# Router top-two selection split over two blocks: ten token tiles handled at the end of the mLSTM block, interleaved with the last logit bias adds

A Trainium2 kernel in raw Bass, reviewed for correctness before it was run.

## The reference

~~~python
import numpy as np
import jax
import jax.numpy as jnp
def _softmax(x, axis=-1):
    return jax.nn.softmax(x, axis=axis)
def _gelu(x):
    return jax.nn.gelu(x, approximate=True)
def _silu(x):
    return jax.nn.silu(x)
def _sigmoid(x):
    return jax.nn.sigmoid(x)
def _layernorm(x, axis=-1, eps=1e-05):
    m = jnp.mean(x, axis=axis, keepdims=True)
    v = jnp.var(x, axis=axis, keepdims=True)
    return (x - m) / jnp.sqrt(v + eps)
def _scatter_add(tgt, idx, src, axis=0):
    return tgt.at[idx].add(src)
def _segment_sum(src, seg, n):
    return jax.ops.segment_sum(src, seg, n)
kernel_name = 'mk_decoder_preln_d1_seqx_r4_4d487b'
def setup_inputs(seed: int=0):
    np.random.seed(seed)
    _w = jnp.asarray
    def _rec_inputs():
        import jax
        import jax.numpy as jnp
        _rk = jax.random.key(seed)
        x = -0.0003929 + 0.9999 * jax.random.normal(jax.random.fold_in(_rk, 1), (8, 256, 256), jnp.float32)
        _lenS = 256 - jax.random.randint(jax.random.fold_in(_rk, 7), (8,), 0, max(1, 256 // 4) + 1, jnp.int32)
        _lenS2 = 256 - jax.random.randint(jax.random.fold_in(_rk, 8), (8,), 0, max(1, 256 // 4) + 1, jnp.int32)
        _ctx_1024P = jax.random.normal(jax.random.fold_in(_rk, 11), (8, 16, 256), jnp.float32)
        _ctx_1024c = jax.random.dirichlet(jax.random.fold_in(_rk, 511), 0.3 * jnp.ones((16,), jnp.float32), (8, 256))
        _ctx_1024t = jnp.einsum('bsk,bkd->bsd', _ctx_1024c, _ctx_1024P)
        _ctx_1024t = _ctx_1024t * jax.lax.rsqrt(jnp.mean(jnp.square(_ctx_1024t)) + 1e-12) * 0.953939
        ctx_1024 = 2.81802e-05 + 1.00001 * (_ctx_1024t + 0.3 * jax.random.normal(jax.random.fold_in(_rk, 611), (8, 256, 256), jnp.float32))
        itok_SxS2_0_2016 = jax.random.randint(jax.random.fold_in(_rk, 12), (256, 256), 0, 2017, jnp.int32)
        return (x, ctx_1024, itok_SxS2_0_2016)
    x, ctx_1024, itok_SxS2_0_2016 = _rec_inputs()
    def _L0_attn_setup():
        import jax, jax.numpy as jnp
        import numpy as np
        H = 16
        key = jax.random.key(seed)
        ks = jax.random.split(key, 7)
        B, L, D, d = (1, 256, 256, 256 // H)
        s = 0.02
        return {'x': jax.random.normal(ks[0], (B, L, D), jnp.float32), 'Wq': jax.random.normal(ks[1], (D, D), jnp.float32) * s, 'Wk': jax.random.normal(ks[2], (D, D), jnp.float32) * s, 'Wv': jax.random.normal(ks[3], (D, D), jnp.float32) * s, 'Wo': jax.random.normal(ks[4], (D, D), jnp.float32) * s, 'gw': jax.random.normal(ks[5], (1, d), jnp.float32) * s, 'sw': jax.random.normal(ks[6], (1, d), jnp.float32) * s}
    _L0_attn_all = _L0_attn_setup()
    _L0_attn_in = {k: v for k, v in _L0_attn_all.items() if k in ('Wq', 'Wk', 'Wv', 'Wo', 'gw', 'sw')}
    del _L0_attn_all
    def _L0_xattn_setup():
        import jax, jax.numpy as jnp
        import numpy as np
        B, S, DIM, NH = (64, 64, 256, 8)
        DH = DIM // NH
        EPS = 1e-06
        LN_EPS = 1e-05
        def _make_hops(n):
            hops = np.zeros((n, n), dtype=np.int64)
            cur = 1
            for i in range(n):
                for j in range(i + 1, n):
                    hops[i, j] = cur
                    hops[j, i] = cur
                    cur += 1
            return (hops, cur)
        def _mlstm_forward(q, k, v, igate_w, igate_b, fgate_w, fgate_b, rpe, ln_w, ln_b, hops):
            Bq, Sq, _ = q.shape
            pos_emb = rpe[hops]
            gate_in = jnp.concatenate([q, k, v], axis=-1)
            ig = gate_in @ igate_w.T + igate_b
            fg = gate_in @ fgate_w.T + fgate_b
            ig = jnp.transpose(ig, (0, 2, 1))
            fg = jnp.transpose(fg, (0, 2, 1))
            qh = q.reshape(Bq, Sq, NH, DH).transpose(0, 2, 1, 3)
            kh = k.reshape(Bq, Sq, NH, DH).transpose(0, 2, 1, 3)
            vh = v.reshape(Bq, Sq, NH, DH).transpose(0, 2, 1, 3)
            log_f = jax.nn.log_sigmoid(fg)
            csum = jnp.cumsum(log_f, axis=-1)
            csum = jnp.concatenate([jnp.zeros((Bq, NH, 1), csum.dtype), csum], axis=-1)
            lfm = csum[:, :, :, None] - csum[:, :, None, :]
            ltr = jnp.tril(jnp.ones((Sq, Sq), dtype=bool))
            log_fg_matrix = jnp.where(ltr, lfm[:, :, 1:, 1:], -jnp.inf)
            log_D = log_fg_matrix + ig[:, :, None, :]
            max_log_D = jnp.max(log_D, axis=-1, keepdims=True)
            D = jnp.exp(log_D - max_log_D)
            k_scaled = kh / np.sqrt(DH).astype(np.float32)
            pe = pos_emb.reshape(Sq, Sq, NH, DH)
            k_hop = jnp.einsum('bhvc,vmhc->bhvm', qh, pe)
            qk = jnp.einsum('bhsd,bhtd->bhst', qh, k_scaled)
            C = (qk + k_hop) * D
            normalizer = jnp.maximum(jnp.abs(jnp.sum(C, axis=-1, keepdims=True)), jnp.exp(-max_log_D))
            Cn = C / (normalizer + EPS)
            h = Cn @ vh
            mu = jnp.mean(h, axis=-1, keepdims=True)
            var = jnp.mean(jnp.square(h - mu), axis=-1, keepdims=True)
            hn = (h - mu) / jnp.sqrt(var + LN_EPS)
            w = (1.0 + ln_w).reshape(NH, DH)
            b = ln_b.reshape(NH, DH)
            hn = hn * w[None, :, None, :] + b[None, :, None, :]
            return hn.transpose(0, 2, 1, 3).reshape(Bq, Sq, DIM)
        key = jax.random.key(seed)
        ks = jax.random.split(key, 8)
        hops_np, curnum = _make_hops(S)
        return {'q': jax.random.normal(ks[0], (B, S, DIM), dtype=jnp.float32), 'k': jax.random.normal(ks[1], (B, S, DIM), dtype=jnp.float32), 'v': jax.random.normal(ks[2], (B, S, DIM), dtype=jnp.float32), 'igate_w': jax.random.normal(ks[3], (NH, 3 * DIM), dtype=jnp.float32) * 0.02, 'igate_b': jax.random.normal(ks[4], (NH,), dtype=jnp.float32) * 0.1, 'fgate_w': jax.random.normal(ks[5], (NH, 3 * DIM), dtype=jnp.float32) * 0.02, 'fgate_b': jnp.linspace(3.0, 6.0, NH, dtype=jnp.float32), 'rpe': jax.random.normal(ks[6], (curnum, DIM), dtype=jnp.float32) * 0.02, 'ln_w': jax.random.normal(ks[7], (DIM,), dtype=jnp.float32) * 0.1, 'ln_b': jnp.zeros((DIM,), dtype=jnp.float32), 'hops': jnp.asarray(hops_np)}
    _L0_xattn_all = _L0_xattn_setup()
    _L0_xattn_in = {k: v for k, v in _L0_xattn_all.items() if k in ('igate_w', 'igate_b', 'fgate_w', 'fgate_b', 'rpe', 'ln_w', 'ln_b')}
    del _L0_xattn_all
    def _L0_ffn_setup():
        import jax, jax.numpy as jnp
        import numpy as np
        B, L, D, I, E, K = (2, 512, 256, 1024, 8, 2)
        LN_EPS = 1e-05
        def _layernorm(x, g, b):
            m = jnp.mean(x, axis=-1, keepdims=True)
            v = jnp.mean(jnp.square(x - m), axis=-1, keepdims=True)
            return (x - m) * jax.lax.rsqrt(v + LN_EPS) * g + b
        key = jax.random.key(seed)
        ks = jax.random.split(key, 4)
        return {'hidden_states': jax.random.normal(ks[0], (B, L, D), dtype=jnp.float32), 'rn_g': jnp.ones((D,), jnp.float32), 'rn_b': jnp.zeros((D,), jnp.float32), 'router_w': jax.random.normal(ks[1], (E, D), jnp.float32) * 0.02, 'router_b': jnp.zeros((E,), jnp.float32), 'ln_g': jnp.ones((E, D), jnp.float32), 'ln_b': jnp.zeros((E, D), jnp.float32), 'w1': jax.random.normal(ks[2], (E, D, I), jnp.float32) * 0.02, 'b1': jnp.zeros((E, I), jnp.float32), 'w2': jax.random.normal(ks[3], (E, I, D), jnp.float32) * 0.02, 'b2': jnp.zeros((E, D), jnp.float32)}
    _L0_ffn_all = _L0_ffn_setup()
    _L0_ffn_in = {k: v for k, v in _L0_ffn_all.items() if k in ('rn_g', 'rn_b', 'router_w', 'router_b', 'ln_g', 'ln_b', 'w1', 'b1', 'w2', 'b2')}
    del _L0_ffn_all
    return {'x': x, 'ctx_1024': ctx_1024, 'itok_SxS2_0_2016': itok_SxS2_0_2016, 'L0_attn_Wq': _L0_attn_in['Wq'], 'L0_attn_Wk': _L0_attn_in['Wk'], 'L0_attn_Wv': _L0_attn_in['Wv'], 'L0_attn_Wo': _L0_attn_in['Wo'], 'L0_attn_gw': _L0_attn_in['gw'], 'L0_attn_sw': _L0_attn_in['sw'], 'L0_xattn_igate_w': _L0_xattn_in['igate_w'], 'L0_xattn_igate_b': _L0_xattn_in['igate_b'], 'L0_xattn_fgate_w': _L0_xattn_in['fgate_w'], 'L0_xattn_fgate_b': _L0_xattn_in['fgate_b'], 'L0_xattn_rpe': _L0_xattn_in['rpe'], 'L0_xattn_ln_w': _L0_xattn_in['ln_w'], 'L0_xattn_ln_b': _L0_xattn_in['ln_b'], 'L0_ffn_rn_g': _L0_ffn_in['rn_g'], 'L0_ffn_rn_b': _L0_ffn_in['rn_b'], 'L0_ffn_router_w': _L0_ffn_in['router_w'], 'L0_ffn_router_b': _L0_ffn_in['router_b'], 'L0_ffn_ln_g': _L0_ffn_in['ln_g'], 'L0_ffn_ln_b': _L0_ffn_in['ln_b'], 'L0_ffn_w1': _L0_ffn_in['w1'], 'L0_ffn_b1': _L0_ffn_in['b1'], 'L0_ffn_w2': _L0_ffn_in['w2'], 'L0_ffn_b2': _L0_ffn_in['b2']}
def reference(x, ctx_1024, itok_SxS2_0_2016, L0_attn_Wq, L0_attn_Wk, L0_attn_Wv, L0_attn_Wo, L0_attn_gw, L0_attn_sw, L0_xattn_igate_w, L0_xattn_igate_b, L0_xattn_fgate_w, L0_xattn_fgate_b, L0_xattn_rpe, L0_xattn_ln_w, L0_xattn_ln_b, L0_ffn_rn_g, L0_ffn_rn_b, L0_ffn_router_w, L0_ffn_router_b, L0_ffn_ln_g, L0_ffn_ln_b, L0_ffn_w1, L0_ffn_b1, L0_ffn_w2, L0_ffn_b2):
    import jax
    import jax.numpy as jnp
    def _L0_attn_ref(x, Wq, Wk, Wv, Wo, gw, sw):
        import jax, jax.numpy as jnp
        import numpy as np
        H = 16
        B, L, D = x.shape
        d = D // H
        Q = (x @ Wq.T).reshape(B, L, H, d)
        K = (x @ Wk.T).reshape(B, L, H, d)
        V = (x @ Wv.T).reshape(B, L, H, d)
        KV = jnp.einsum('blhd,blhe->blhde', K, V)
        g = jax.nn.sigmoid(x.reshape(B, L, H, d) @ gw.T)
        g = jnp.clip(g, 1e-06, None)
        log_c = jnp.clip(jnp.cumsum(jnp.log(g), axis=1), -30.0, 30.0)
        Gc = (jnp.exp(log_c) + 1e-06)[..., None]
        R = jax.nn.silu(K @ sw.T)[..., None]
        S = jnp.cumsum(KV * R / Gc, axis=1) * Gc
        out = jnp.einsum('blhd,blhde->blhe', Q, S).reshape(B, L, D)
        return out @ Wo.T
    def _L0_xattn_ref(q, k, v, igate_w, igate_b, fgate_w, fgate_b, rpe, ln_w, ln_b, hops):
        import jax, jax.numpy as jnp
        import numpy as np
        B, S, DIM, NH = (64, 64, 256, 8)
        DH = DIM // NH
        EPS = 1e-06
        LN_EPS = 1e-05
        def _make_hops(n):
            hops = np.zeros((n, n), dtype=np.int64)
            cur = 1
            for i in range(n):
                for j in range(i + 1, n):
                    hops[i, j] = cur
                    hops[j, i] = cur
                    cur += 1
            return (hops, cur)
        def _mlstm_forward(q, k, v, igate_w, igate_b, fgate_w, fgate_b, rpe, ln_w, ln_b, hops):
            Bq, Sq, _ = q.shape
            pos_emb = rpe[hops]
            gate_in = jnp.concatenate([q, k, v], axis=-1)
            ig = gate_in @ igate_w.T + igate_b
            fg = gate_in @ fgate_w.T + fgate_b
            ig = jnp.transpose(ig, (0, 2, 1))
            fg = jnp.transpose(fg, (0, 2, 1))
            qh = q.reshape(Bq, Sq, NH, DH).transpose(0, 2, 1, 3)
            kh = k.reshape(Bq, Sq, NH, DH).transpose(0, 2, 1, 3)
            vh = v.reshape(Bq, Sq, NH, DH).transpose(0, 2, 1, 3)
            log_f = jax.nn.log_sigmoid(fg)
            csum = jnp.cumsum(log_f, axis=-1)
            csum = jnp.concatenate([jnp.zeros((Bq, NH, 1), csum.dtype), csum], axis=-1)
            lfm = csum[:, :, :, None] - csum[:, :, None, :]
            ltr = jnp.tril(jnp.ones((Sq, Sq), dtype=bool))
            log_fg_matrix = jnp.where(ltr, lfm[:, :, 1:, 1:], -jnp.inf)
            log_D = log_fg_matrix + ig[:, :, None, :]
            max_log_D = jnp.max(log_D, axis=-1, keepdims=True)
            D = jnp.exp(log_D - max_log_D)
            k_scaled = kh / np.sqrt(DH).astype(np.float32)
            pe = pos_emb.reshape(Sq, Sq, NH, DH)
            k_hop = jnp.einsum('bhvc,vmhc->bhvm', qh, pe)
            qk = jnp.einsum('bhsd,bhtd->bhst', qh, k_scaled)
            C = (qk + k_hop) * D
            normalizer = jnp.maximum(jnp.abs(jnp.sum(C, axis=-1, keepdims=True)), jnp.exp(-max_log_D))
            Cn = C / (normalizer + EPS)
            h = Cn @ vh
            mu = jnp.mean(h, axis=-1, keepdims=True)
            var = jnp.mean(jnp.square(h - mu), axis=-1, keepdims=True)
            hn = (h - mu) / jnp.sqrt(var + LN_EPS)
            w = (1.0 + ln_w).reshape(NH, DH)
            b = ln_b.reshape(NH, DH)
            hn = hn * w[None, :, None, :] + b[None, :, None, :]
            return hn.transpose(0, 2, 1, 3).reshape(Bq, Sq, DIM)
        return _mlstm_forward(q, k, v, igate_w, igate_b, fgate_w, fgate_b, rpe, ln_w, ln_b, hops)
    def _L0_ffn_ref(hidden_states, rn_g, rn_b, router_w, router_b, ln_g, ln_b, w1, b1, w2, b2):
        import jax, jax.numpy as jnp
        import numpy as np
        B, L, D, I, E, K = (2, 512, 256, 1024, 8, 2)
        LN_EPS = 1e-05
        def _layernorm(x, g, b):
            m = jnp.mean(x, axis=-1, keepdims=True)
            v = jnp.mean(jnp.square(x - m), axis=-1, keepdims=True)
            return (x - m) * jax.lax.rsqrt(v + LN_EPS) * g + b
        normed = _layernorm(hidden_states, rn_g, rn_b)
        logits = (jnp.einsum('bld,ed->ble', normed, router_w) + router_b).astype(jnp.float32)
        top_w, top_idx = jax.lax.top_k(logits, K)
        top_w = jax.nn.softmax(top_w, axis=-1).astype(hidden_states.dtype)
        onehot = jax.nn.one_hot(top_idx, E, dtype=top_w.dtype)
        combine = jnp.einsum('blke,blk->ble', onehot, top_w)
        out = jnp.zeros_like(hidden_states)
        for e in range(E):
            h = _layernorm(hidden_states, ln_g[e], ln_b[e])
            h = jax.nn.gelu(jnp.einsum('bld,di->bli', h, w1[e]) + b1[e], approximate=False)
            h = jnp.einsum('bli,id->bld', h, w2[e]) + b2[e]
            out = out + combine[..., e:e + 1] * h
        return out
    x = x + _L0_attn_ref(_layernorm(x, axis=-1), L0_attn_Wq, L0_attn_Wk, L0_attn_Wv, L0_attn_Wo, L0_attn_gw, L0_attn_sw)
    x = x + _L0_xattn_ref(_layernorm(x, axis=-1), ctx_1024, ctx_1024, L0_xattn_igate_w, L0_xattn_igate_b, L0_xattn_fgate_w, L0_xattn_fgate_b, L0_xattn_rpe, L0_xattn_ln_w, L0_xattn_ln_b, itok_SxS2_0_2016)
    x = x + _L0_ffn_ref(_layernorm(x, axis=-1), L0_ffn_rn_g, L0_ffn_rn_b, L0_ffn_router_w, L0_ffn_router_b, L0_ffn_ln_g, L0_ffn_ln_b, L0_ffn_w1, L0_ffn_b1, L0_ffn_w2, L0_ffn_b2)
    return x
_drawn_inputs = setup_inputs
def setup_inputs(seed=0):
    import zlib
    import numpy as np
    out = dict(_drawn_inputs(seed))
    spreads = {'L0_xattn_ln_b': (0.0, 0.1),
     'L0_ffn_rn_g': (1.0, 0.2),
     'L0_ffn_rn_b': (0.0, 0.1),
     'L0_ffn_router_b': (0.0, 0.1),
     'L0_ffn_ln_g': (1.0, 0.2),
     'L0_ffn_ln_b': (0.0, 0.1),
     'L0_ffn_b1': (0.0, 0.1),
     'L0_ffn_b2': (0.0, 0.1)}
    factors = {}
    for name, (base, spread) in spreads.items():
        noise = np.random.default_rng([zlib.crc32(name.encode()), seed]).standard_normal(out[name].shape)
        drawn = base * np.exp(spread * noise) if base else spread * noise
        out[name] = jnp.asarray(drawn.astype(out[name].dtype))
    for name, factor in factors.items():
        out[name] = (out[name] * factor).astype(out[name].dtype)
    return out
~~~

## The kernel before

This version passed the check below.

Parts that the change does not touch are left out, as marked.

~~~python
from contextlib import ExitStack
import numpy as np
import concourse.bass as bass
from concourse import mybir
from concourse.bass import ds
F32 = mybir.dt.float32
I32 = mybir.dt.int32
ALU = mybir.AluOpType
ACT = mybir.ActivationFunctionType
AX = mybir.AxisListType.X
P = 128
B, S, D = 8, 256, 256
T = B * S // P
HA, DA = 16, 16
HX, DX = 8, 32
E, I = 8, 1024
KC = D // P
HC = HA // KC
XC = HX // KC
LN_EPS = 1e-5
MLSTM_EPS = 1e-6
C_ID, C_TRI, C_TRIREV, C_ONE, C_BLK = 0, 128, 256, 384, 512
C_HM16, C_HM32, C_IOTA = 640, 648, 652
C_TOK, C_CNT, C_TILE, C_RESET, C_PAR, C_CENT, C_PAD = 660, 692, 708, 748, 876, 878, 1006
C_POS, C_SLOT, C_W = 1007, 1135, 1174
NT = 2 * B * S // P + E * (P - 1) // P
NBLK = 257
GRP = 8
NBUF = 86
NPT, LAG = 4, 3
NTURNED = 6
GG = 2
LEAD = 6
NMIX = P // GRP
U_W = 17536
NPETR, NLATE = 4, 8
NSPARE = NPETR + NLATE + 4
NKEPT = 14
NFULL = NBUF + NSPARE
NFIRST = NFULL + NKEPT
NGS = 20
PITCH = P + 1
KH_W = 2 * HX * B * PITCH
QP = 32
QL = 16
# ... lines 46 to 83 left out
def build(nc, x_d, ctx_d, ctxr_d, idx_d, cst_d, wqT_d, wkT_d, wvT_d, woT_d, wk_d, gw_d, sw_d, wg_d, gb_d,
          rpe_d, lnw_d, lnb_d, rng_d, rnb_d, rw_d, rb_d, lg_d, lb_d, w1_d, b1_d, w2_d, b2_d, out_d):
    ctx = ExitStack()
    with ctx:
# ... lines 88 to 90 left out
        def sem(name):
            h = stage[0].enter_context(nc.semaphore(name))
# ... lines 93 to 104 left out
        def sb(name, shape, dt=F32):
            return ctx.enter_context(nc.sbuf_tensor(name, shape, dt))
# ... lines 107 to 118 left out
        X = sb("X", [P, T, D])
        QT = sb("QT", [P, KC, B, S])
        G = sb("G", [P, NBUF * D])
        KH, RING = G[:, 0:64 * D], G[:, 64 * D:NBUF * D]
        E1 = sb("E1", [P, 1024])
        U = sb("U", [P, U_W])
        eps_ap = sb("eps", [P, 2])
        pad_v = sb("pad_v", [P, 8])
        PET = sb("PET", [P, NPT, 512])
        GT = sb("GT", [P, 2, 2, HX, B])
        hopi = sb("hopi", [P, NBLK], I32)
        EX = sb("EX", [P, 2, HX * B])
        AT = sb("AT", [P, 2, HX * B])
        pswide = ctx.enter_context(nc.psum_tensor("ps", [P, 8 * 512], F32))
# ... lines 133 to 135 left out
        z_dram = nc.dram_tensor("hidden_rows", [B * S + P, D], F32).ap()
# ... lines 137 to 194 left out
        sp_on = ctx.enter_context(nc.semaphore("sp_on"))
        gat = [ctx.enter_context(nc.semaphore(f"gathered{k}")) for k in range(NGS)]
        gat_late = [ctx.enter_context(nc.semaphore(f"gathered_late{k}")) for k in range(NLATE // GG)]
        turned = sem("turned")
        ld_lnb, x_fin, x_ld, x_st = sem("ld_lnb"), sem("x_fin"), sem("x_ld"), sem("x_st")
        kept_dram = nc.dram_tensor("tokens_kept", [NKEPT * P, D], F32).ap().rearrange("(t p) d -> p t d", p=P)
# ... lines 201 to 216 left out
        NU = 4
# ... lines 218 to 247 left out
        def tokens_sync(sp):
            sp.dma_start(hopi[:, :], idx_d).then_inc(ld_idx, 16)
            sp.dma_start(X[:, 0:4], x_d[0:2].rearrange("b (c p) d -> p (b c) d", p=P)).then_inc(ld_x, 16)
            sp.dma_start(cst[:, :], cst_d).then_inc(ld_cst, 16)
            sp.dma_start(gwc, gw_d).then_inc(ld_s, 16)
            sp.dma_start(swc, sw_d).then_inc(ld_s, 16)
# ... lines 254 to 266 left out
        def tokens_gpsimd(pool):
# ... lines 268 to 291 left out
            for b in range(-1, B + 1):
# ... lines 293 to 321 left out
                if old:
                    pool.wait_ge(xn2_r, b)
                    xt = X[:, 2 * b - 2:2 * b, :]
                    nc.gpsimd.tensor_tensor(xt, xt, lnbb.unsqueeze(1).to_broadcast([P, 2, D]), ALU.add).then_inc(x_fin, 1)
                if now:
                    gather_behind(av_d, NU * b + 4)
# ... lines 328 to 334 left out
        def tokens_tensor(pe):
# ... lines 336 to 342 left out
            def fold_weights():
# ... lines 344 to 350 left out
                pe.wait_ge(w_ready, 2)
            def turn(dst, src, done):
                for k in range(KC):
                    for c in range(2):
# ... lines 355 to 361 left out
            def context_turned(b):
                pe.wait_ge(cx_ld, 16 * (b + 1))
                pe.wait_ge(cl_r, min(b + 2, B))
                turn(bank(7, KC, S), cx, ct_full)
            def queries_turned(b):
                pe.wait_ge(xn2_r, b + 1)
                pe.wait_ge(gct_r, min(b + 2, B))
                turn(bank(6, KC, S), xn2, qt_full)
            def value(b, c):
# ... lines 371 to 469 left out
            def gates(b):
                pe.wait_ge(ct_r, b + 1)
                pe.wait_ge(qt_r, b + 1)
                pe.wait_ge(q_r, min(b + 3, B))
                if b == 0:
                    pe.wait_ge(w_ready, 3)
# ... lines 476 to 543 left out
        def tokens_scalar(act):
# ... lines 545 to 551 left out
            def inv_std(out, var, ready, n, done):
                act.wait_ge(ready, n)
                link(nc.scalar.activation(out, var, ACT.Ln, bias=eps_ap[:, 0:1]))
                nc.scalar.activation(out, out, ACT.Exp, scale=-0.5).then_inc(done, 1)
            def copy(out, src, full, n, done):
                act.wait_ge(full, n)
                nc.scalar.activation(out, src, ACT.Copy).then_inc(done, 1)
            def query(b):
                act.wait_ge(q_full, b + 1)
# ... lines 561 to 567 left out
            def key(b):
                if b >= 1:
                    act.wait_ge(s_full, 2 * b)
                copy(kT, bank(7, KC, S), k_full, b + 1, k_r)
            def plain(out, src):
                return nc.scalar.activation(out, src, ACT.Copy)
            def values(b, c):
# ... lines 575 to 639 left out
        def tokens_vector(dve):
# ... lines 641 to 685 left out
            def sigmoids(b):
# ... lines 687 to 689 left out
                link(nc.vector.reciprocal(eg[u], eg[u]))
                nc.vector.tensor_scalar(coef[u], eg[u][:, :, 0:HA], 1e-6, None, ALU.max).then_inc(g_r, 1)
            def gated_values(b):
                u = b % 2
# ... lines 694 to 715 left out
            def first_queries(j, b0, b1):
# ... lines 717 to 720 left out
                return ins
            def clamp(out, src, full, n, done):
                dve.wait_ge(full, n)
                nc.vector.tensor_scalar(out, src, -30.0, 30.0, ALU.max, ALU.min).then_inc(done, 1)
            for u, c in ((0, 1), (1, 0), (1, 1)):
                nc.vector.memset(v2[u][c], 0.0)
# ... lines 727 to 784 left out
        QA = U[:, KH_W // 2:KH_W // 2 + 2 * QP * 128].rearrange("p (k n j t h b) -> p k n j t h b", k=2, n=QP, j=KC, t=2, h=XC)
        QB = [a.rearrange("p (n j h b) -> p n j h b", n=QL, j=KC, h=XC) for a in (E1[:, :], U[:, KH_W:KH_W + 1024])]
        R = HX * B
# ... lines 788 to 790 left out
        m_dram = nc.dram_tensor("run_max", [R, S + P], F32).ap()[:, 0:S]
# ... lines 792 to 796 left out
        NPAIR = (NBLK + 1) // 2
        NGRP = (NBLK + GRP - 1) // GRP
        NPA, NPB = P // QP, (NBLK - P + QL - 1) // QL
        Q_CHAIN, Q_TURN, Q_FOUR = 9, 14, 24
        NAHEAD, TLEAD = LAG, 4
# ... lines 802 to 805 left out
        def turn_copy(copy, wait, q):
# ... lines 807 to 809 left out
            w = len(tiles(q)) * KC * P
            copy(PET[:, q % NPT, 0:w], bank(turn_bank(q), 512)[:, 0:w]).then_inc(pet_r[q % 2], 1)
        def mixed(g):
            o = 512 * (4 + 2 * (g % 2))
# ... lines 814 to 866 left out
        with nc.Block() as block:
# ... lines 868 to 877 left out
            def _(pool):
                tokens_gpsimd(pool)
                for n in range(NFIRST, NBLK):
                    evenly = (n - NFIRST) * (NPAIR - LEAD) // (NBLK - NFIRST) + 1
                    pool.wait_ge(turned, max(last_in(n) // 2 + 1, min(evenly, n // 2 - LEAD)))
                    gather(pool, n)
            @block.tensor
# ... lines 885 to 930 left out
            def _(act):
# ... lines 932 to 938 left out
                def second_piece(h):
# ... lines 940 to 942 left out
                    if h == XC - 1:
                        ins.then_inc(q_a, 1)
                def copy(out, src):
                    return nc.scalar.activation(out, src, ACT.Copy)
                def log_sigmoid():
# ... lines 948 to 954 left out
                for q in range(NAHEAD, NPAIR + LAG + 2):
# ... lines 956 to 968 left out
                    if q >= 4 + LAG and (q - LAG) % 4 == 0 and g < NGRP:
                        act.wait_ge(prod, min((g + 1) * GRP, NBLK + 1) // 2)
                        if g == 0:
                            act.wait_ge(x_fin, B)
                        if g < NMIX:
                            copy(mixed_out(g), mixed(g)[:, :, 1]).then_inc(side_cp, 1)
                        elif g % 2 == 0:
                            if g == NMIX:
                                copy(KHx[:, 0, :, P:P + 1], single(g)[:, :, 0:1])
                            w = min(GRP, NBLK - g * GRP)
                            copy(KHx[:, 1, :, g * GRP - P:g * GRP - P + w], single(g)[:, :, 0:w]).then_inc(kh_cp[g % 2], 1)
            @block.vector
            def _(dve):
                tokens_vector(dve)
                def query_piece(k):
                    query_free(dve.wait_ge, k)
                    for out, src in query_sides(k, 0):
                        n = out.shape[1]
                        ins = nc.vector.tensor_tensor(out, src.unsqueeze(2).to_broadcast([P, n, XC, B]),
                                                      hm32.unsqueeze(1).unsqueeze(3).to_broadcast([P, n, XC, B]), ALU.mult)
                    ins.then_inc(q_v, 1)
                def select(g):
                    dve.wait_ge(side_cp, g + 1)
                    for j in range(KC):
                        w = 1 if g == 0 else 0
                        n0 = g * GRP + w
                        ins = nc.vector.copy_predicated(mixed_out(g)[:, j, :, w:GRP],
                                                        tri.bitcast(I32)[:, n0 - 1:(g + 1) * GRP - 1].unsqueeze(1)
                                                        .to_broadcast([P, XC * B, GRP - w]),
                                                        mixed(g)[:, j, 0, :, w:GRP])
# ... lines 999 to 1001 left out
                for q in range(NAHEAD, NPAIR + LAG + 2):
# ... lines 1003 to 1009 left out
                    if q == Q_CHAIN:
                        dve.wait_ge(r_full, 1)
                        dve.wait_ge(r_ln, 1)
                        link(nc.vector.scalar_tensor_tensor(r_t, fg, 0.0, r_l, ALU.min, ALU.subtract))
                        link(nc.vector.tensor_tensor_scan(r_F, r_one, r_t, 0.0, ALU.mult, ALU.add))
                        link(nc.vector.tensor_tensor(r_a, ig, r_F, ALU.subtract))
                        nc.vector.tensor_tensor_scan(r_M, r_a, r_a, -3.0e38, ALU.max, ALU.max).then_inc(r_M_r, 1)
                        dve.wait_ge(r_M_r, 1)
                        nc.vector.tensor_tensor(r_ml, r_F, r_M, ALU.add)
                        nc.vector.tensor_copy(r_rev, r_a[:, S - 1:P - 1:-1]).then_inc(r_am, 1)
                    g = (q - 4 - LAG) // 4
                    if q >= 4 + LAG and (q - LAG) % 4 == 0 and g < NGRP:
                        if g < NMIX:
                            select(g)
                        elif g % 2 == 1:
                            dve.wait_ge(prod, min((g + 1) * GRP, NBLK + 1) // 2)
                            nc.vector.tensor_copy(KHx[:, 1, :, g * GRP - P:(g + 1) * GRP - P], single(g)).then_inc(kh_cp[g % 2], 1)
        cp = Carve(PET[:, :, :].rearrange("p a b -> p (a b)"), NPT * 512)
        NVX, NREP = DX + 1, 3
        v1 = [cp(2, HX, NVX) for _ in range(2)]
        lnwb = cp(D)
        rwT, rngc, rnbc, rbb = cp(KC, E), cp(KC), cp(KC), cp(E)
        kept = cp.at - (KC * E + 2 * KC + E)
        co = Carve(G, NBUF * D)
        ND = 8
        Dm = [co(XC, S + P) for _ in range(ND)]
        tt = [co(XC, S + P) for _ in range(2)]
        mx = [co(2, D) for _ in range(2)]
        assert co.at == 64 * D
        mk = [co(KC, S) for _ in range(2)]
        hs = [co(2, HX, NVX) for _ in range(2)]
        sq = co(2, HX, DX)
        hn = [co(2, HX, DX) for _ in range(2)]
        nrm, var, inv = [[co(2, HX) for _ in range(2)] for _ in range(3)]
        stage[0] = late
        m_ld, w_one, v1_one = sem("m_ld"), sem("m_w_one"), sem("m_v1_one")
        mx_ld, keys_full, mk_r, cent_full, v1_r = sems("m_mx_ld"), sem("m_keys_full"), sem("m_mk_r"), sem("m_cent_full"), sem("m_v1_r")
        nm_ld, far_add, D_r = sems("m_nm_ld", ND), sem("m_far_add"), sem("m_D_r")
        s_full, add_r, c_r, pv_full = sem("m_s_full"), sem("m_add_r"), sem("m_c_r"), sem("m_pv_full")
        hs_r, sq_r, var_r, inv_r, hn_r, w_r, x2_r = (
            sem("m_hs_r"), sem("m_sq_r"), sem("m_var_r"), sem("m_inv_r"), sem("m_hn_r"), sem("m_w_r"), sem("m_x2_r"))
        m_ch, m_ach, w_ch = sem("m_ch"), sem("m_ach"), sem("m_w_ch")
        NUNIT = KC * B
        w1_ld, w2_ld, f_st = sem("w1_ld"), sem("w2_ld"), sem("f_st")
        cw = Carve(U[:, KH_W:U_W], U_W - KH_W)
        hid = [QT[:, :, b, :] for b in range(B)]
        fst = [cw(2, 6) for _ in range(B)]
        fmv = [cw(2, 2) for _ in range(B)]
        frs = [cw(2) for _ in range(B)]
        rwp, LG = cw(KC, E), cw(T, E)
        b1s, lgs, lbs = cw(E, I // P), cw(E, KC), cw(E, KC)
        rnbb = GT[:, :, :, :, :].rearrange("p a b c d -> p (a b c d)").rearrange("p (k n) -> p k n", k=KC)
        zs = [a.rearrange("p (k s) -> p k s", k=KC) for a in (E1[:, 0:512], E1[:, 512:1024], co(512), co(512))]
        NZ, NRP = 4, 16
        f_w, f_rb, f_rs = sem("f_w"), sem("f_rb"), sem("f_rs")
        fst_r, fmv_r, frs_r, f_ln = sem("fst_r"), sem("fmv_r"), sem("frs_r"), sem("f_ln")
        hid_r, hT_full, hT_cp, lg_full, lg_cp, z_st = (
            sem("hid_r"), sem("hT_full"), sem("hT_cp"), sem("lg_full"), sem("lg_cp"), sem("z_st"))
        w1s = KHf[:, :, :, :, 0:P]
        w2s = KH[:, 0:E * (I // P) * D].rearrange("p (e n d) -> p e n d", e=E, n=I // P)
        def load_w1(sp, e, k):
            sp.dma_start(w1s[:, k, :, e], w1_d[e, k * P:(k + 1) * P].rearrange("p (c n) -> p c n", n=P)).then_inc(w1_ld, 16)
        def load_w2(sp, e):
            sp.dma_start(w2s[:, e], w2_d[e].rearrange("(k p) n -> p k n", p=P)).then_inc(w2_ld, 16)
        with nc.Block() as block:
            @block.sync
            def _(sp):
                def context(b):
                    if b >= 2:
                        sp.wait_ge(keys_full, b - 1)
                    sp.dma_start(mx[b % 2][:, 0], ctx_d[b, 0:P]).then_inc(mx_ld[b % 2], 16)
                    sp.dma_start(mx[b % 2][:, 1], ctxr_d[b]).then_inc(mx_ld[b % 2], 16)
                def run_max(u):
                    b, j = u // KC, u % KC
                    if u >= ND:
                        sp.wait_ge(pv_full, u - ND + 1)
                    m = m_dram.rearrange("(h b) s -> b h s", b=B)[b:b + 1, j * XC:(j + 1) * XC]
                    sp.dma_start(Dm[u % ND][:, :, 0:S], m.rearrange("o h s -> (o h) s").partition_broadcast(P)).then_inc(nm_ld[u % ND], 16)
                context(0)
                run_max(0)
                run_max(1)
                context(1)
                for dst, src in ((lnwb, lnw_d.partition_broadcast(P)), (rwT, rw_d.rearrange("(k p) n -> p k n", p=P)),
                                 (rngc, rng_d), (rnbc, rnb_d), (rbb, rb_d.partition_broadcast(P))):
                    sp.dma_start(dst, src).then_inc(m_ld, 16)
                for u in range(2, NUNIT):
                    run_max(u)
                    if u % 2 == 0 and u // 2 + 1 < B:
                        context(u // 2 + 1)
                    if u >= 4:
                        e = u // 2 - 2
                        sp.wait_ge(add_r, 2 * e + 2)
                        load_w1(sp, e, u % 2)
                sp.dma_start(b1s, b1_d.rearrange("e p n -> p e n")).then_inc(w1_ld, 16)
                sp.dma_start(lgs, lg_d.rearrange("e p n -> p e n")).then_inc(w1_ld, 16)
                sp.dma_start(lbs, lb_d.rearrange("e p n -> p e n")).then_inc(w1_ld, 16)
                def tiles_dead(e):
                    return min(NUNIT, ND + min(ND, -(-(e + 1) * (I // P) * D // (XC * (S + P)))))
                for e in range(3):
                    sp.wait_ge(pv_full, tiles_dead(e))
                    load_w2(sp, e)
# ... lines 1111 to 1120 left out
            def _(pool):
                def mask(u):
                    pool.wait_ge(nm_ld[u % ND], 16 * (u // ND + 1))
                    d = Dm[u % ND]
                    for base, step, dst, src in ((1 - P, 1, d[:, :, S:S + P], d[:, :, P:S]), (0, -1, d[:, :, 0:P], d[:, :, 0:P])):
                        ins = nc.gpsimd.affine_select(dst, src, pattern=[[0, XC], [1, P]], compare_op=ALU.is_ge, fill=never,
                                                      base=base, channel_multiplier=step)
                    ins.then_inc(far_add, 1)
                def residual(b):
                    pool.wait_ge(hn_r, b + 1)
                    h = hn[b % 2].rearrange("p c h d -> p c (h d)")
                    nc.gpsimd.tensor_tensor(h, h, lnwb.unsqueeze(1).to_broadcast([P, 2, D]), ALU.mult).then_inc(w_r, 1)
                    pool.wait_ge(w_r, b + 1)
                    xt = X[:, 2 * b:2 * b + 2, :]
# ... lines 1135 to 1151 left out
            def _(pe):
# ... lines 1153 to 1169 left out
                def score(u):
# ... lines 1171 to 1175 left out
                    for hh in range(XC):
                        r = slice(32 * hh, 32 * hh + 32)
                        pe.matmul(bank(hh, S), mk[b % 2][r, j, 0:P], QT[r, j, b, :], start=True, stop=True)
                    for hh in range(XC):
                        r = slice(32 * hh, 32 * hh + 32)
                        mm = pe.matmul(bank(hh, S + P)[:, S:S + P], mk[b % 2][r, j, P:S], QT[r, j, b, P:S], start=True, stop=True)
                    mm.then_inc(s_full, 1)
# ... lines 1183 to 1342 left out
            def _(dve):
                link = Chain(dve, m_ch)
                def add(u):
                    b, j = u // KC, u % KC
                    hs4 = slice(j * XC, (j + 1) * XC)
                    s = pswide[:, 0:4 * 512].rearrange("p (h x) -> p h x", h=XC)
                    dve.wait_ge(s_full, u + 1)
# ... lines 1350 to 1360 left out
                def spread(b):
                    u = b % 2
                    exv = EX[:, :, :].rearrange("p c (h b) -> p c h b", b=B)[:, :, :, b]
                    dve.wait_ge(hs_r, b + 1)
                    link(nc.vector.scalar_tensor_tensor(nrm[u], hs[u][:, :, :, DX], -1.0, hs[u][:, :, :, DX], ALU.mult, ALU.max))
                    link(nc.vector.scalar_tensor_tensor(nrm[u], nrm[u], MLSTM_EPS, exv, ALU.add, ALU.max))
                    link(nc.vector.scalar_tensor_tensor(nrm[u], nrm[u], LN_EPS, nrm[u], ALU.mult, ALU.mult))
                    dve.wait_ge(sq_r, b + 1)
                    link(nc.vector.tensor_reduce(out=var[u].rearrange("p c h -> p (c h)"),
                                                 in_=sq.rearrange("p c h d -> p (c h) d"), op=ALU.add, axis=AX))
                    nc.vector.scalar_tensor_tensor(var[u], var[u], 1.0 / DX, nrm[u], ALU.mult, ALU.add).then_inc(var_r, 1)
                def scale(b):
                    u = b % 2
                    dve.wait_ge(inv_r, b + 1)
                    if b >= 2:
                        dve.wait_ge(x2_r, b - 1)
                    nc.vector.tensor_tensor(hn[u], hs[u][:, :, :, 0:DX], inv[u].unsqueeze(3).to_broadcast([P, 2, HX, DX]),
                                            ALU.mult).then_inc(hn_r, 1)
                pads = [0]
# ... lines 1380 to 1394 left out
                def hidden_rows(b):
# ... lines 1396 to 1399 left out
                    ins.then_inc(hid_r, 1)
                def add_bias(b):
                    dve.wait_ge(lg_full, b + 1)
                    nc.vector.tensor_tensor(LG[:, 2 * b:2 * b + 2, :], bank(7 - b % 2, 2, NRP, E)[:, :, 0, :],
                                            rbb.unsqueeze(1).to_broadcast([P, 2, E]), ALU.add).then_inc(lg_cp, 1)
                def router_weights():
                    dve.wait_ge(m_ld, 16 * 5)
# ... lines 1407 to 1417 left out
                        scale(u // 2 - 1)
                    if u == 6:
                        router_weights()
                moments(0)
                moments(1)
                mean_var(0)
                moments(2)
                mean_var(1)
                moments(3)
                mean_var(2)
                hidden_rows(0)
                hidden_rows(1)
                spread(B - 1)
                hidden_rows(2)
                scale(B - 1)
                dve.wait_ge(f_rb, 1)
                nc.vector.tensor_tensor(rbb, bank(6, E), rbb, ALU.add).then_inc(f_rs, 1)
                dve.wait_ge(f_rs, 1)
                add_bias(0)
                moments(4)
                mean_var(3)
                moments(5)
                mean_var(4)
                moments(6)
                add_bias(1)
                mean_var(5)
                mean_var(6)
                hidden_rows(3)
                hidden_rows(4)
                add_bias(2)
                moments(7)
                hidden_rows(5)
                mean_var(7)
                hidden_rows(6)
                add_bias(3)
                hidden_rows(7)
                for b in range(4, B):
                    add_bias(b)
        early.close()
        cl = Carve(PET[:, :, :].rearrange("p a b -> p (a b)"), kept)
        posh = QT[:, :, :, :].rearrange("p j b s -> p (j b s)").rearrange("p (k n) -> p k n", n=P)
        open_, base = cw(NT, E), cw(E)
        ntile, tile_end, tile_f, slot_f = cw(E), cw(E), cw(NT), cw(2 * T)
        b1c = [cw(I // P) for _ in range(2)]
        fill_f, tok_f, wgt = cw(NT), cw(NT), cw(NT)
        LG2, EQ = cl(T, E), cl(T, E)
        OH = [cl(T, E) for _ in range(2)]
        picked, upto, slot_of = cl(E, T), cl(E, T), cl(E, T)
        over = LG2.rearrange("p t e -> p (t e)").rearrange("p (e t) -> p e t", e=E)
        M1, M2, IX, PR = cl(T), cl(T), cl(T), cl(T)
        pair_w, pos, first_of = cl(2 * T), cl(2 * T), cl(2 * T)
        pool_pad = cw(8)
        f_ch, f_df, f_ex, f_pk, f_ps = sem("f_ch"), sem("f_df"), sem("f_ex"), sem("f_pk"), sem("f_ps")
        in_tile, wts_r, pos_r, filled_full, tok_r = (
            sem("in_tile"), sem("wts_r"), sem("pos_r"), sem("filled_full"), sem("tok_r"))
        b2_ld = sem("b2_ld")
        f_ov, f_so, f_hit = sem("f_ov"), sem("f_so"), sem("f_hit")
        NI = I // P
        cg = Carve(RING, 22 * D)
        z_in = [cg(D) for _ in range(2)]
        hT = [cg(KC, P) for _ in range(2)]
        gel = [cg(NI, P) for _ in range(2)]
        ysb = [cg(D) for _ in range(2)]
        b2bc = cg(E, D)
        NPL = 3
        load = RING[:, 0:NPL * 2 * T * NT].rearrange("p (a k n) -> p a k n", a=NPL, n=NT)
        w1c = [QT[:, u].rearrange("p b s -> p (b s)").rearrange("p (k c n) -> p k c n", k=KC, n=P) for u in range(2)]
        tok, tokg = slots[:, 0:2], slots[:, 2:4]
        Z_full, h_r, w1_v, w1_a, U_full, gel_r, Y_full, y_r, put, tokg_r = counters = [
            sem(n) for n in ("Z_full", "h_r", "w1_v", "w1_a", "U_full", "gel_r", "Y_full", "y_r", "put", "tokg_r")]
        z_ld, y_b, scat = sems("z_ld"), sem("y_b"), sem("scat")
        NPOS = 8
        def done(m):
            return m + 3
        def each_tile(eng, step, ahead=0):
            pairs = (NT - 3) // 2
            with eng.Fori(0, pairs) as i:
                for u in range(2):
                    step(2 * i + u, u, i)
            for n in range(2 * pairs, NT):
                step(n, n % 2, n // 2)
        def live(n):
            return not isinstance(n, int) or n < NT
        def one(n):
            return ds(n, 1)
        def w1_of(e, k):
            return w1s[:, k, :, one(e)].rearrange("p c o n -> p c (o n)")
        with nc.Block() as block:
# ... lines 1506 to 1519 left out
            def _(pool):
                def fetch(u):
                    pool.indirect_dma_start(out=z_in[u], out_offset=None, in_=z_dram,
                                            in_offset=bass.IndirectOffsetOnAxis(ap=tokg[:, u:u + 1], axis=0)) \
                        .then_inc(z_ld[u], 16)
                pool.wait_ge(z_st, 16 * (B + 1))
# ... lines 1526 to 1531 left out
                def step(n, u, i):
# ... lines 1533 to 1537 left out
                    nc.gpsimd.tensor_tensor(pool_pad[:, 2 * u:2 * u + 1], ones[:, 0:1], ones[:, 1:2], ALU.mult)
                    pool.indirect_dma_start(out=out_d, out_offset=bass.IndirectOffsetOnAxis(ap=tok[:, u:u + 1], axis=0),
                                            in_=ysb[u], in_offset=None, bounds_check=B * S + P - 1, oob_is_err=True,
                                            compute_op=ALU.add).then_inc(scat, 16)
# ... lines 1542 to 1546 left out
            def _(pe):
# ... lines 1548 to 1550 left out
                pe.wait_ge(f_pk, 1)
                pe.matmul(bank(0, T * E), tri, picked.rearrange("p e t -> p (e t)"), start=True, stop=True)
                pe.matmul(bank(1, T * E), ones, picked.rearrange("p e t -> p (e t)"), start=True, stop=True).then_inc(f_ps, 1)
                keep_going(9)
                for k in range(2 * T):
# ... lines 1556 to 1589 left out
                up(0, 0, 0)
                pe.wait_ge(w2_ld, 16 * E)
                def step(n, u, i):
                    if live(n + 1):
                        up(n + 1, 1 - u, i + u)
                    if live(n + 2):
                        turn_z(n + 2, u, i + 1)
                    down(n, u, i)
                each_tile(pe, step)
            @block.scalar
            def _(act):
                act.wait_ge(f_df, 1)
                nc.scalar.activation(M2, M2, ACT.Exp).then_inc(f_ex, 1)
                def weights(n, u, i):
                    e = act.value_load(tile_e[0:1, one(n)], min_val=0, max_val=E - 1)
                    act.wait_ge(U_full, done(n - 2))
                    nc.scalar.activation(w1c[u][:, 1], w1_of(e, 1), ACT.Copy) \
                        .then_inc(w1_a, 1)
                act.preload_act_table(ACT.Gelu)
                act.wait_ge(w1_ld, 16 * (3 + 2 * E))
                act.wait_ge(tok_r, 1)
                weights(0, 0, 0)
                weights(1, 1, 0)
                def step(n, u, i):
                    act.wait_ge(U_full, done(n))
                    act.wait_ge(Y_full, done(n - 2))
                    for c in range(NI):
                        ins = nc.scalar.activation(gel[u][:, c, :], bank(1 + 2 * u + c // 4, 4, P)[:, c % 4], ACT.Gelu,
                                                   bias=b1c[u][:, c:c + 1])
                    ins.then_inc(gel_r, 1)
                    if live(n + 2):
                        weights(n + 2, u, i + 1)
                each_tile(act, step)
            @block.vector
            def _(dve):
                link = Chain(dve, f_ch)
                iota = cst[:, C_IOTA:C_IOTA + E].unsqueeze(1).to_broadcast([P, T, E])
                def wide(a):
                    return a.unsqueeze(2).to_broadcast([P, T, E])
                src = LG
                for k, m in enumerate((M1, M2)):
                    link(nc.vector.tensor_reduce(out=m, in_=src, op=ALU.max, axis=AX))
                    link(nc.vector.tensor_tensor(EQ, src, wide(m), ALU.is_ge))
                    link(nc.vector.tensor_tensor(EQ, EQ, iota, ALU.mult))
                    link(nc.vector.tensor_reduce(out=IX, in_=EQ, op=ALU.min, axis=AX))
                    link(nc.vector.tensor_tensor(OH[k], iota, wide(IX), ALU.is_equal))
                    if k == 0:
                        link(nc.vector.tensor_scalar(LG2, OH[0], -3.0e38, None, ALU.mult))
                        link(nc.vector.tensor_tensor(LG2, LG2, LG, ALU.add))
                        src = LG2
                nc.vector.tensor_tensor(picked.rearrange("p e t -> p t e"), OH[0], OH[1], ALU.add).then_inc(f_pk, 1)
                nc.vector.tensor_tensor(M2, M2, M1, ALU.subtract).then_inc(f_df, 1)
                dve.wait_ge(f_ex, 1)
                link(nc.vector.tensor_scalar(PR, M2, 1.0, None, ALU.add))
                link(nc.vector.reciprocal(pair_w[:, 0:T], PR))
                link(nc.vector.tensor_tensor(pair_w[:, T:2 * T], M2, pair_w[:, 0:T], ALU.mult))
                dve.wait_ge(f_ps, 1)
                count = bank(1, E, T)
                link(nc.vector.tensor_tensor_scan(upto.rearrange("p e t -> p (e t)"), cst[:, C_RESET:C_RESET + E * T],
                                                  count.rearrange("p e t -> p (e t)"), 0.0, ALU.mult, ALU.add))
                nc.vector.tensor_tensor(over, upto[:, :, T - 1:T].to_broadcast([P, E, T]),
                                        cst[:, C_CNT:C_CNT + T].unsqueeze(1).to_broadcast([P, E, T]), ALU.is_gt).then_inc(f_ov, 1)
                nc.vector.tensor_tensor(slot_of, upto, count, ALU.subtract).then_inc(f_so, 1)
                dve.wait_ge(f_ov, 1)
                nc.vector.tensor_reduce(out=ntile, in_=over, op=ALU.add, axis=AX).then_inc(f_ov, 1)
                dve.wait_ge(f_so, 1)
                nc.vector.tensor_tensor(slot_of, bank(0, E, T), slot_of, ALU.add).then_inc(f_so, 1)
                dve.wait_ge(f_ov, 2)
                link(nc.vector.tensor_tensor_scan(tile_end, ones[:, 0:E], ntile, 0.0, ALU.mult, ALU.add))
                link(nc.vector.tensor_tensor(base, tile_end, ntile, ALU.subtract))
                link(nc.vector.tensor_scalar(base, base, float(P), -1.0, ALU.mult, ALU.add))
                dve.wait_ge(f_so, 2)
                link(nc.vector.tensor_tensor(slot_of, slot_of, base.unsqueeze(2).to_broadcast([P, E, T]), ALU.add))
                for k, q in enumerate((EQ, LG2)):
                    nc.vector.tensor_tensor(q, OH[k], slot_of.rearrange("p e t -> p t e"), ALU.mult).then_inc(f_hit, 1)
                for k, q in enumerate((EQ, LG2)):
                    dve.wait_ge(f_hit, k + 1)
                    ins = nc.vector.tensor_reduce(out=slot_f[:, k * T:(k + 1) * T], in_=q, op=ALU.add, axis=AX)
                link(ins)
                link(nc.vector.tensor_copy(slots[:, :], slot_f))
                link(nc.vector.tensor_scalar(slots[:, :], slots[:, :], P - 1, None, ALU.bitwise_and))
                link(nc.vector.tensor_copy(pos, slots[:, :]))
                link(nc.vector.tensor_tensor(first_of, slot_f, pos, ALU.subtract))
                dve.wait_ge(z_st, 16 * (B + 1))
                def one_hot(g):
                    ks = slice(g * NPOS, (g + 1) * NPOS)
                    nc.vector.tensor_tensor(posh[:, ks], in_tile_at.unsqueeze(1).to_broadcast([P, NPOS, P]),
                                            pos[:, ks].unsqueeze(2).to_broadcast([P, NPOS, P]), ALU.is_equal).then_inc(pos_r, 1)
                def planes(h):
                    ks = slice(h * T, (h + 1) * T)
                    nc.vector.tensor_tensor(load[:, 0, ks], first_slot.unsqueeze(1).to_broadcast([P, T, NT]),
                                            first_of[:, ks].unsqueeze(2).to_broadcast([P, T, NT]), ALU.is_equal).then_inc(in_tile, 1)
                    dve.wait_ge(in_tile, h + 1)
                    nc.vector.tensor_tensor(load[:, 1, ks], load[:, 0, ks], tok_id[:, ks].unsqueeze(2).to_broadcast([P, T, NT]), ALU.mult)
                    nc.vector.tensor_tensor(load[:, 2, ks], load[:, 0, ks], pair_w[:, ks].unsqueeze(2).to_broadcast([P, T, NT]),
                                            ALU.mult).then_inc(wts_r, 1)
                for h in range(2):
                    planes(h)
                    for g in range(h * T // NPOS, (h + 1) * T // NPOS):
                        one_hot(g)
                link(nc.vector.tensor_tensor(open_, tile_end.unsqueeze(1).to_broadcast([P, NT, E]),
                                             cst[:, C_TILE:C_TILE + NT].unsqueeze(2).to_broadcast([P, NT, E]), ALU.is_le))
                link(nc.vector.tensor_reduce(out=tile_f, in_=open_, op=ALU.add, axis=AX))
                link(nc.vector.tensor_scalar(tile_e[:, :], tile_f, float(E - 1), None, ALU.min))
                dve.wait_ge(filled_full, 1)
                found = bank(2, NPL, NT)
                link(nc.vector.tensor_scalar(fill_f, found[:, 0], 1.0, cst[:, C_PAD:C_PAD + 1], ALU.subtract, ALU.mult))
                nc.vector.tensor_tensor(tokg, found[:, 1, 0:2], fill_f[:, 0:2], ALU.add).then_inc(tok_r, 1)
                nc.vector.tensor_tensor(tok_f, found[:, 1], fill_f, ALU.add)
# ... lines 1699 to 1739 left out
def kernel(**inputs):
# ... lines 1741 to 1744 left out
    arrays = {
# ... lines 1746 to 1748 left out
        "wk": v["L0_attn_Wk"], "gw": np.tile(v["L0_attn_gw"].reshape(DA, 1), (HC, 1)),
        "sw": np.tile(v["L0_attn_sw"].reshape(DA, 1), (HC, 1)), "wg": wg,
# ... lines 1751 to 1761 left out
    args = [nc.dram_tensor(k, a.shape, mybir.dt.from_np(a.dtype), kind="ExternalInput").ap() for k, a in arrays.items()]
    out = nc.dram_tensor("out", (B * S + P, D), F32, kind="ExternalOutput").ap()
# ... lines 1764 to 1766 left out
~~~

## The change

The top-two expert selection was a chain of dependent VectorE instructions over all sixteen token tiles at the start of the routing block. The change factors it into `top_two(link, ts, between)` and runs it for the first ten tiles while the last batches' logits are still being computed. The bias add for batch 5 stands between two steps of the chain, and the one for batch 6 follows its last step. The routing block then handles only the remaining six tiles, and the scratch carve-out moves up so that both blocks share the same tiles.

~~~diff
--- before.py
+++ after.py
@@ -1064,14 +1064,38 @@
         f_w, f_rb, f_rs = sem("f_w"), sem("f_rb"), sem("f_rs")
         fst_r, fmv_r, frs_r, f_ln = sem("fst_r"), sem("fmv_r"), sem("frs_r"), sem("f_ln")
         hid_r, hT_full, hT_cp, lg_full, lg_cp, z_st = (
             sem("hid_r"), sem("hT_full"), sem("hT_cp"), sem("lg_full"), sem("lg_cp"), sem("z_st"))
+        cl = Carve(PET[:, :, :].rearrange("p a b -> p (a b)"), kept)
+        LG2, EQ = cl(T, E), cl(T, E)
+        OH = [cl(T, E) for _ in range(2)]
+        picked, upto, slot_of = cl(E, T), cl(E, T), cl(E, T)
+        M1, M2, IX, PR = cl(T), cl(T), cl(T), cl(T)
+        NEARLY = 10
         w1s = KHf[:, :, :, :, 0:P]
         w2s = KH[:, 0:E * (I // P) * D].rearrange("p (e n d) -> p e n d", e=E, n=I // P)
         def load_w1(sp, e, k):
             sp.dma_start(w1s[:, k, :, e], w1_d[e, k * P:(k + 1) * P].rearrange("p (c n) -> p c n", n=P)).then_inc(w1_ld, 16)
         def load_w2(sp, e):
             sp.dma_start(w2s[:, e], w2_d[e].rearrange("(k p) n -> p k n", p=P)).then_inc(w2_ld, 16)
+        def top_two(link, ts, between):
+            n = ts.stop - ts.start
+            iota = cst[:, C_IOTA:C_IOTA + E].unsqueeze(1).to_broadcast([P, n, E])
+            def wide(a):
+                return a[:, ts].unsqueeze(2).to_broadcast([P, n, E])
+            src = LG
+            for k, m in enumerate((M1, M2)):
+                link(nc.vector.tensor_reduce(out=m[:, ts], in_=src[:, ts], op=ALU.max, axis=AX))
+                link(nc.vector.tensor_tensor(EQ[:, ts], src[:, ts], wide(m), ALU.is_ge))
+                link(nc.vector.tensor_tensor(EQ[:, ts], EQ[:, ts], iota, ALU.mult))
+                between(2 * k)
+                link(nc.vector.tensor_reduce(out=IX[:, ts], in_=EQ[:, ts], op=ALU.min, axis=AX))
+                link(nc.vector.tensor_tensor(OH[k][:, ts], iota, wide(IX), ALU.is_equal))
+                between(2 * k + 1)
+                if k == 0:
+                    link(nc.vector.tensor_scalar(LG2[:, ts], OH[0][:, ts], -3.0e38, None, ALU.mult))
+                    link(nc.vector.tensor_tensor(LG2[:, ts], LG2[:, ts], LG[:, ts], ALU.add))
+                    src = LG2
         with nc.Block() as block:
             @block.sync
             def _(sp):
                 def context(b):
@@ -1450,22 +1474,23 @@
                 mean_var(7)
                 hidden_rows(6)
                 add_bias(3)
                 hidden_rows(7)
-                for b in range(4, B):
-                    add_bias(b)
+                add_bias(4)
+                def rest(k):
+                    if k == 1:
+                        add_bias(5)
+                    if k == 3:
+                        add_bias(6)
+                top_two(link, slice(0, NEARLY), rest)
+                add_bias(7)
         early.close()
-        cl = Carve(PET[:, :, :].rearrange("p a b -> p (a b)"), kept)
         posh = QT[:, :, :, :].rearrange("p j b s -> p (j b s)").rearrange("p (k n) -> p k n", n=P)
         open_, base = cw(NT, E), cw(E)
         ntile, tile_end, tile_f, slot_f = cw(E), cw(E), cw(NT), cw(2 * T)
         b1c = [cw(I // P) for _ in range(2)]
         fill_f, tok_f, wgt = cw(NT), cw(NT), cw(NT)
-        LG2, EQ = cl(T, E), cl(T, E)
-        OH = [cl(T, E) for _ in range(2)]
-        picked, upto, slot_of = cl(E, T), cl(E, T), cl(E, T)
         over = LG2.rearrange("p t e -> p (t e)").rearrange("p (e t) -> p e t", e=E)
-        M1, M2, IX, PR = cl(T), cl(T), cl(T), cl(T)
         pair_w, pos, first_of = cl(2 * T), cl(2 * T), cl(2 * T)
         pool_pad = cw(8)
         f_ch, f_df, f_ex, f_pk, f_ps = sem("f_ch"), sem("f_df"), sem("f_ex"), sem("f_pk"), sem("f_ps")
         in_tile, wts_r, pos_r, filled_full, tok_r = (
@@ -1622,22 +1647,9 @@
                 each_tile(act, step)
             @block.vector
             def _(dve):
                 link = Chain(dve, f_ch)
-                iota = cst[:, C_IOTA:C_IOTA + E].unsqueeze(1).to_broadcast([P, T, E])
-                def wide(a):
-                    return a.unsqueeze(2).to_broadcast([P, T, E])
-                src = LG
-                for k, m in enumerate((M1, M2)):
-                    link(nc.vector.tensor_reduce(out=m, in_=src, op=ALU.max, axis=AX))
-                    link(nc.vector.tensor_tensor(EQ, src, wide(m), ALU.is_ge))
-                    link(nc.vector.tensor_tensor(EQ, EQ, iota, ALU.mult))
-                    link(nc.vector.tensor_reduce(out=IX, in_=EQ, op=ALU.min, axis=AX))
-                    link(nc.vector.tensor_tensor(OH[k], iota, wide(IX), ALU.is_equal))
-                    if k == 0:
-                        link(nc.vector.tensor_scalar(LG2, OH[0], -3.0e38, None, ALU.mult))
-                        link(nc.vector.tensor_tensor(LG2, LG2, LG, ALU.add))
-                        src = LG2
+                top_two(link, slice(NEARLY, T), lambda k: None)
                 nc.vector.tensor_tensor(picked.rearrange("p e t -> p t e"), OH[0], OH[1], ALU.add).then_inc(f_pk, 1)
                 nc.vector.tensor_tensor(M2, M2, M1, ALU.subtract).then_inc(f_df, 1)
                 dve.wait_ge(f_ex, 1)
                 link(nc.vector.tensor_scalar(PR, M2, 1.0, None, ALU.add))
~~~

## The check

The check is the build for the chip, then a run in the instruction-level simulator with its race detector on. The run must end, and the outputs must be finite and agree with the reference within bounds. The ways it can end:

A. it passes
B. a data race: two accesses to the same memory (SBUF, PSUM or DRAM) that nothing orders, a PSUM bank conflict among them
C. a semaphore race: a wait that different increments can meet, or an increment or clear that is not ordered with a wait and can change what the wait sees
D. deadlock or hang: instructions wait on each other for ever, whether the build finds the cycle, the simulator stops, or the run times out
E. NaN or inf turns up in an output or on the way
F. wrong values: finite, but they differ from the reference by more than the check allows
G. a read of memory that was never written or still holds another tile's data, or an access out of bounds
H. the build refuses the kernel: no space, an operand or instruction that the hardware rules do not allow, or a check of the builder such as low-precision accumulation
I. the chip stops the program with an error

## The review, before the run

**Scratch memory.** `cl` now exists in the earlier block.
- Sizes: each `v1` is 2·8·33 = 528 columns, so the two take PET 0–1055. `lnwb` takes 1056–1311, so `kept` = 1312.
- `LG2`, `EQ`, `OH`, `picked`, `upto`, `slot_of`, `M1`, `M2`, `IX` and `PR` end at column 960, inside the dead `v1` buffers. `rwT`, `rngc`, `rnbc` and `rbb` lie above `kept` and are untouched.
- The carve order is unchanged, so `pair_w`, `pos` and `first_of` stay where they were.

**PE reads of `v1` against the new writes.** `spread(B - 1)` waits `hs_r` at 8. The name and flow imply that this follows the last PV matmul, although that line is not shown. The new writes come well after it. `lnwb` is not overlapped. Safe.

**Tile range.** `add_bias(b)` writes `LG[:, 2 * b:2 * b + 2, :]`, so b = 0..4 covers tiles 0–9, which matches `NEARLY = 10`. `add_bias(5)` and `add_bias(6)` write tiles 10–13 and `add_bias(7)` writes 14–15. The early pass reads none of these.

**Second block.** `top_two(link, slice(NEARLY, T), ...)` reads tiles 10–15 across a block boundary. The old code read `LG` across the same boundary and passed. `picked` and `M2 - M1` read both halves, each ordered by the boundary or by a link.

**Semaphores and progress.** `lg_cp` still rises once per batch in order, and `lg_full` is awaited in order. Logits alternate between banks 7 and 6. Batch 5 can need only earlier bias adds, which are already issued, so no cycle appears. `m_ch` continues its Python count through the same `link` object.

**Shapes and numerics.** `wide(m)` broadcasts [P, n] to [P, n, E], and `iota` has n rows. All arithmetic is per tile, so the split changes no value.

**Inside the chain.** Every dependent step is wrapped in `link`. The instruction is already emitted when `link` receives it, so `link` can only attach an increment and wait afterwards. It protects the successor of its argument, not the argument itself.

**Least trusted place: entry into the early chain.** The DVE stream is:
1. `hidden_rows(7)`
2. `add_bias(4)`: wait `lg_full` ≥ 5, write `LG[:, 8:10]`, `.then_inc(lg_cp, 1)`
3. `tensor_reduce(out=m[:, ts], in_=src[:, ts], ...)` with `src = LG` and `ts` = 0..9

Nothing on DVE waits for `lg_cp` ≥ 5 between steps 2 and 3. The wait on `lg_full` proves that the matmul finished, not that the add landed. The first link wait comes only after the reduce.

Tiles 8–9 are therefore read by the instruction directly behind their writer. Tiles 6–7 from `add_bias(3)` have no visible completion wait either. PE's reuse of bank 7 for batch 4 can at most imply that batch 2's add is done.

The old code had no such hazard, because the block boundary stood between the last add and the first reduce.

The Trainium skill (VectorE: DVE Perf Modes) says that the drain between VectorE instructions does not make a same-engine read-after-write safe, and that AWS's compiler treats such a pair as needing a semaphore. The kernel observes this elsewhere. `rbb` is followed by `dve.wait_ge(f_rs, 1)` before `add_bias(0)`, the `r_M` scan by `dve.wait_ge(r_M_r, 1)`, and `load[:, 0]` by `dve.wait_ge(in_tile, h + 1)`. A detector that makes those waits necessary should report `LG` here. The remedy is `dve.wait_ge(lg_cp, 5)` before the early call.

The run could still pass if the detector treats VectorE program order as sufficient, since in-order simulation would give correct values.

Chances: A 17%, B 74%, C 2%, D 2%, E 1%, F 2%, G 1%, H 1%, I 0%.

Forecast: B

## The result

The version failed with a data race.

~~~text
RaceCondition: Single-core race (core 0)
READ(U) without proper synchronization with prior op WRITE(U) which is DVE instruction #594, but this READ is only synchronized with DVE instructions through #591.
Prior Instruction I-6860 : DVE TensorTensor wait:S[lg_full]>=4 out=[dt.float32@U_set+16720:[[17536, 128], [1, 16]]] in=[dt.float32@ps_set+3072:[[4096, 128], [128, 2], [1, 8]], dt.float32@PET_set+1332:[[2048, 128], [0, 2], [1, 8]]] op=AluOpType.add  update:S[lg_cp]++1
Current Instruction I-6866 : DVE TensorReduce out=[dt.float32@PET_set+896:[[2048, 128], [1, 10]]] in=[dt.float32@U_set+16672:[[17536, 128], [8, 10], [1, 8]]] op=AluOpType.max axis=AxisListType.X  update:S[m_ch]++1
~~~

## The repair

A later version passed the same check. Against the failing version:

~~~diff
--- before.py
+++ after.py
@@ -1475,18 +1475,19 @@
                 hidden_rows(6)
                 add_bias(3)
                 hidden_rows(7)
                 add_bias(4)
                 def rest(k):
                     if k == 1:
                         add_bias(5)
                     if k == 3:
                         add_bias(6)
+                dve.wait_ge(lg_cp, 5)
                 top_two(link, slice(0, NEARLY), rest)
                 add_bias(7)
         early.close()
         posh = QT[:, :, :, :].rearrange("p j b s -> p (j b s)").rearrange("p (k n) -> p k n", n=P)
         open_, base = cw(NT, E), cw(E)
         ntile, tile_end, tile_f, slot_f = cw(E), cw(E), cw(NT), cw(2 * T)
         b1c = [cw(I // P) for _ in range(2)]
         fill_f, tok_f, wgt = cw(NT), cw(NT), cw(NT)
         over = LG2.rearrange("p t e -> p (t e)").rearrange("p (e t) -> p e t", e=E)
~~~

## Why

**The fault.** After the change these calls stand near the end of the earlier block's VectorE stream:

- `add_bias(3)`
- `hidden_rows(7)`
- `add_bias(4)`
- `top_two(link, slice(0, NEARLY), rest)`

The first instruction in `top_two` is `nc.vector.tensor_reduce(out=m[:, ts], in_=src[:, ts], op=ALU.max, axis=AX)`, with `src = LG` and tiles 0–9. Each `add_bias(b)` writes `LG[:, 2 * b:2 * b + 2, :]` and signals only through `.then_inc(lg_cp, 1)`. No line shown makes VectorE wait for that count before the reduce. `link` cannot help, because the reduce has been emitted by the time `link` receives it.

**Reading the message.** The reduce reads `U_set+16672` with `[8, 10], [1, 8]`, so `LG` starts at 16672 and the read covers 16672 to 16751. The prior write is 16 words at `U_set+16720`. That is 48 words in, which is tile 6. It waits on `S[lg_full]>=4` and reads `ps_set+3072`, which is bank 6. All three facts fit b = 3: 2·3 = 6, 3 + 1 = 4 and 7 − 3 % 2 = 6. The reported write is therefore `add_bias(3)`, with tiles 6–7.

The reduce writes `PET_set+896`, which is `M1` after seven carvings of 128 words. It carries `update:S[m_ch]++1` and no wait.

The write is DVE instruction #594, and the read is ordered only after instructions through #591. `add_bias(4)` comes later in the stream than `add_bias(3)` and writes 16736 to 16751, inside the same read. By the same statement it is not ordered either, though the message names only one pair.

The wait on `lg_full` inside `add_bias(4)` shows that PE produced its logits. It does not show that `add_bias(3)` or `add_bias(4)` itself landed.

Before the change, the reduce over `LG` was in the next block. That version passed with the block boundary between the last bias add and the reduce.

**The repair.** One line does it: `dve.wait_ge(lg_cp, 5)` before `top_two`. At that point in VectorE order exactly five `add_bias` calls have been issued (0 to 4), and each adds 1. The count reaches 5 only when all five have completed, and `add_bias(5)` comes later. The wait therefore covers the reported pair and the `add_bias(4)` pair alike.

This is a cure rather than a way to quiet the check, because it waits on the writers' own completion before the read. It cannot wait for ever on anything behind it, since all five writers come before it on the same engine.

The rest of the change is untouched and the later version passes. That covers the carve moved up into `PET`, the `rest` callback, the split at `NEARLY = 10` and the second `top_two` over tiles 10–15. None of these was the cause.

**Not settled.** Which event orders the read after #591 is not visible, because `hidden_rows` and the PE code for the logits are left out. The run stopped at this race, so whether the failing version's values were right is not shown.

## On a chip

It may do harm: the Trainium skill (VectorE: DVE Perf Modes) reports stale same-engine reads with no semaphore, including the tail of a tile that the previous instruction wrote, and `add_bias(4)` stands directly in front of the reduce. The reported pair is less exposed, because other VectorE instructions lie between and the same page found that one such instruction removed the staleness in its measurements. A stale logit in `LG` could pick the wrong expert; this was not run on a chip.

## The review in hindsight

The forecast and the cause were right. The deciding step was to write out the VectorE stream at the entry to the early chain and ask what waits on `lg_cp`: "Nothing on DVE waits for `lg_cp` ≥ 5 between steps 2 and 3." The review also kept apart what `lg_full` proves and what it does not, and it proposed the line that the repair uses.

The message names `add_bias(3)` rather than the `add_bias(4)` that the review put first. The review did list it: "Tiles 6–7 from `add_bias(3)` have no visible completion wait either."

Its layout arithmetic holds too. The message places `rbb` at `PET_set+1332`, which is `kept` = 1312 plus 16 + 2 + 2 words. The step that took `hs_r` from its name and the flow could not be checked in the lines shown, and the later version passed with it.

## What to carry to other kernels

When work moves forward across a block boundary, list every operand that the moved instructions read and find the wait that now covers each writer, the reading engine's own earlier writes included. A chaining helper that takes an instruction already emitted orders only what follows it, so check what orders the head of the chain behind its writers, such as a wait of its own or a block boundary. A wait on a producer's input semaphore does not show that the producer's output has landed; wait on something that does, such as the semaphore that the producer itself increments, with a count that it can reach only when all of those writes have completed (here five writes of one increment each).
